# A change to a kernel

A Trainium2 kernel in raw Bass. Each change is traced through the code before it is run; then its result is given, and at the end why.

## The inputs

From the reference program:

~~~python
kernel_name = 'mk_cond_resid_d4_seqx_r2_c32cd9'
~~~

The reference program's inputs, by name, type and shape:

~~~text
x: float32 [2, 2048, 512]
cond_512: float32 [2, 256]
itok_BxS_0_999: int32 [2, 2048]
itok_BxS_0_4: int32 [2, 2048]
cond_64: float32 [2, 64]
fside_Bx32_0: float32 [2, 32]
mask_BxS_ik0: int32 [2, 2048]
L0_cond_k_aff_w: float32 [512, 256]
L0_cond_k_aff_b: float32 [512]
L0_cond_k_w: float32 [512, 512]
L0_cond_k_b: float32 [512]
L0_cond_o_aff_w: float32 [512, 256]
L0_cond_o_aff_b: float32 [512]
L0_cond_o_w: float32 [512, 512]
L0_cond_o_b: float32 [512]
L1_cond_W_dec: float32 [256, 15390]
L1_cond_b_dec: float32 [15390]
L1_cond_V: float32 [30, 512]
L2_cond_weight: float32 [512, 512]
L2_cond_bias: float32 [512]
L2_cond_affine_w: float32 [512, 256]
L2_cond_affine_b: float32 [512]
L3_cond_pw_g: float32 [500, 512]
L3_cond_pw_b: float32 [500, 512]
L3_cond_cp_g: float32 [5, 512]
L3_cond_cp_b: float32 [5, 512]
L3_cond_tm_g: float32 [5, 512]
L3_cond_tm_b: float32 [5, 512]
L3_cond_ms_g: float32 [3, 512]
L3_cond_ms_b: float32 [3, 512]
L3_cond_mem_W1: float32 [256, 512]
L3_cond_mem_b1: float32 [512]
L3_cond_mem_W2: float32 [512, 512]
L3_cond_mem_b2: float32 [512]
L3_cond_mem_g: float32 [512]
L3_cond_mem_be: float32 [512]
L3_cond_noi_W1: float32 [64, 512]
L3_cond_noi_b1: float32 [512]
L3_cond_noi_W2: float32 [512, 512]
L3_cond_noi_b2: float32 [512]
L3_cond_noi_g: float32 [512]
L3_cond_noi_be: float32 [512]
L3_cond_res_W1: float32 [32, 512]
L3_cond_res_b1: float32 [512]
L3_cond_res_W2: float32 [512, 512]
L3_cond_res_b2: float32 [512]
L3_cond_res_g: float32 [512]
L3_cond_res_be: float32 [512]
L3_cond_int_W1: float32 [3072, 512]
L3_cond_int_b1: float32 [512]
L3_cond_int_W2: float32 [512, 512]
L3_cond_int_b2: float32 [512]
L3_cond_int_g: float32 [512]
L3_cond_int_be: float32 [512]
L3_cond_aw: float32 [6]
~~~

## The kernel

This version passes the check below. Parts that the changes do not touch are left out, as marked.

~~~python
import numpy as np
import concourse.bass as bass
from concourse import mybir
from contextlib import ExitStack
F32 = mybir.dt.float32
F32R = mybir.dt.float32r
I32 = mybir.dt.int32
ALU = mybir.AluOpType
ACT = mybir.ActivationFunctionType
AX = mybir.AxisListType.X
B, N, F = 2, 2048, 512
P = 128
T = B * N // P
TB = N // P
C = F // P
# ... lines 16 to 19 left out
S = 256
# ... lines 21 to 27 left out
LOW = 32
RANK = 30
# ... lines 30 to 52 left out
def later(t, n):
    return t >= n
# ... lines 55 to 61 left out
def square_sums(nc, out, wsq, stsq):
    for o in range(C):
        for c in range(C):
            mm = nc.tensor.matmul(out[:, o, :], wsq[:, c, o * P:(o + 1) * P], stsq[:, c, :], start=c == 0, stop=c == C - 1)
    return mm
# ... lines 67 to 117 left out
def run_order(engine, attend, prepare, split, refine, lift=None, low_rank=None, chunk=None, begin=None, first_end=None):
    for kind, s in order(engine):
# ... lines 120 to 122 left out
        elif kind == "split":
            split(s)
        elif kind == "refine":
            refine(s, lambda o, s=s: 0 <= s - o < T)
        elif kind == "lift" and lift:
            lift(s)
        elif kind == "low_rank" and low_rank:
            low_rank(s)
        elif kind == "chunk" and chunk:
            chunk(0, s)
        elif kind == "begin" and begin:
            begin()
        elif kind == "first_end" and first_end:
            first_end(0, s)
SPLITS = ("x", "t", "s", "h", "out")
# ... lines 138 to 144 stand in the diff
    (wk_hi, wk_lo), (wo_hi, wo_lo) = A["W"]
    bc, mask_lr, mask_rr, bias_k, bias_o = A["bc"], A["mask_lr"], A["mask_rr"], A["bias_k"], A["bias_o"]
    x_in, xh, xl, kb, kt, k_diag, v, low_s, e, at, at_diag, om, oh, ol, xb = (
        A[n] for n in ("x_in", "xh", "xl", "kb", "kt", "k_diag", "v", "low", "e", "at", "at_diag", "om", "oh", "ol", "xb"))
    mx, total, rinv = A["mx"], A["total"], A["rinv"]
    cond_wide, u_row, u_got, u_t_room, v_rows, v_t, r_rows_room, a_buf, tab_part, fold = (
        A[n] for n in ("cond_wide", "u_row", "u_got", "u_t", "v_rows", "v_t", "r_rows", "a_buf", "tab_part", "fold"))
    u_t, r_rows = u_t_room[0:B * LOW, :], r_rows_room[0:B * LOW, :]
    aff, aff_bt, wsq, style2, stsq, vareps, minus_half, bias_t, last_w, last_b, last_u, last_m = (
        A[n] for n in ("aff2", "aff2_bt", "wsq2", "style2_t", "stsq2", "vareps2", "minus_half2", "bias2_t", "last_w", "last_b", "last_u", "last_m"))
    Wt, u_parts, v_parts, tab, tables = M["W"], M["u_parts"], M["v_parts"], M["tab"], M["tables"]
    scale2, bias2, bias1, codes, ids = (tables[n] for n in ("scale2", "bias2", "bias1", "codes", "ids"))
    half, xt, fh, fl, z, y, x3s, xn, h1, tt, ss, h, g_out, f2, o, path, comp, scal = (
        M[n] for n in ("half", "xt", "fh", "fl", "z", "y", "x3s", "xn", "h1", "tt", "ss", "h", "g_out", "f2", "o", "path", "comp", "scal"))
# ... lines 159 to 162 left out
    ones = v_t[:, :, :, :].rearrange("p c b k -> p (c b k)")[:, 0:P]
    pick, select, sq_wide, row_sums = A["pick"], A["select"], A["sq_wide"], u_row
    affs = (wsq[:, 0:2, :], wsq[:, 2:4, :])
# ... lines 166 to 168 left out
    mlp_w1 = (raw[0][:, 0:2, :], raw[0][0:64, 2, :], raw[0][0:32, 3, :])
    mlp_w2 = raw[1:4]
    mlp_h1, mlp_h2, mlp_t = xb[0], xb[2], u_got[:, 0:C * MLP_ROWS].rearrange("p (c r) -> p c r", c=C)
    vec_b1, vec_b2, vec_g, vec_be = a_buf[0], a_buf[1], u_t_room, r_rows_room
# ... lines 173 to 177 left out
    staged_raw = {"x": raw[0], "t": raw[1], "s": raw[2], "h": raw[3], "out": out_raw}
# ... lines 179 to 181 left out
    with ExitStack() as ctx:
        _, ps, sem = allocator(nc, ctx, sems)
        with ExitStack() as early:
# ... lines 185 to 191 left out
            ps_u = ps0("ps_u", [P, F])
            ps_x = ps0("ps_x", [P, F])
# ... lines 194 to 197 left out
        ps_z = ps("ps_z", [P, WIDE])
        ps_v2 = ps("ps_v2", [P, WIDE])
        ps_tab = ps_u
        ps_first = ps_x[:, 0:C * B].rearrange("p (c b) -> p c b", c=C)
        ps_pairs = ps_x[:, 0:2 * C * B].rearrange("p (c j b) -> p c j b", c=C, j=2)
        ps_h = ps_u
# ... lines 204 to 207 left out
        x3_turned = tp[0][:, :, :].rearrange("p c q -> p (c q)")
        ps_style = ps_x[:, 0:C * B].rearrange("p (c b) -> p c b", c=C)
        ps_last = ps_x[0:B * LOW, C * B:C * B + B]
# ... lines 211 to 217 stand in the diff
        wo_in = sem("wo_in")
        mlp1_in = sem("mlp1_in")
        mlp2_in = sem("mlp2_in")
# ... lines 221 to 243 left out
        r_step = sem("r_step")
        v_step = sem("v_step")
        demod2_step = sem("demod2_step")
# ... lines 247 to 273 left out
        u_stored = sem("u_stored")
# ... lines 275 to 278 left out
        raw_in = [sem(f"raw_in{i}") for i in range(4)]
        style_mm = sem("style2_mm")
        style_ready = sem("style2_ready")
# ... lines 282 to 284 left out
        const_ready = sem("const_ready")
        a_mm = sem("a_mm")
        a_sum_ready = sem("a_sum_ready")
        a_hi_ready = sem("a_hi_ready")
        a_lo_ready = sem("a_lo_ready")
        a_stored = [sem(f"a_stored{i}") for i in range(2)]
# ... lines 291 to 294 left out
        part_ready = sem("tab_part_ready")
# ... lines 296 to 307 left out
        u_done = sem("u_done")
# ... lines 309 to 342 left out
        def u_round(s):
            r, odd = divmod(s - U_AT, 2)
            return r, not odd and 0 <= r < ROUNDS
# ... lines 346 to 353 left out
        def _(sp):
# ... lines 355 to 379 left out
            def attend(s, has):
# ... lines 381 to 399 left out
                r, due = u_round(s - 1)
# ... lines 401 to 413 left out
            def prepare(s):
                if s == 0:
                    sp.dma_start(w_raw[1][:, :, :], I["w_o_t"].rearrange("(c p) f -> p c f", p=P)).then_inc(wo_in, 16)
                    sp.dma_start(table_at[0:MLP_ROWS, :], I["table_rows"]).then_inc(wo_in, 16)
                    for j, n in enumerate(MLPS):
                        sp.dma_start(mlp_w2[j][:, :, :], I[f"{n}_W2"].rearrange("(c p) f -> p c f", p=P)).then_inc(mlp2_in, 16)
                if s == 4:
                    sp.wait_ge(pads_zero, 4)
                    for b in range(B):
                        sp.dma_start(last_w[:, :, b, 0:RANK], I["dec_last_w"].rearrange("(c p) k -> p c k", p=P)).then_inc(small_in, 16)
                        sp.dma_start(last_b[b * LOW:b * LOW + RANK, :], I["dec_last_b"]).then_inc(small_in, 16)
# ... lines 425 to 428 left out
                if s == 6:
                    sp.wait_ge(pads_zero, 6)
                    for q in range(Q):
                        sp.dma_start(v_rows[LOW * q:LOW * q + RANK, :], I["V"]).then_inc(low_rows_in, 16)
                    for b in range(B):
                        sp.dma_start(tab_part[b * LOW:b * LOW + RANK, :], I["dec_bt"]).then_inc(low_rows_in, 16)
                if s == 16:
                    sp.wait_ge(dec_used, ROUNDS - 2)
                    sp.dma_start(raw[3][:, :, :], raw_source(I, "w_2_t")).then_inc(raw_in[3], 16)
                if s == 18:
                    sp.wait_ge(dec_used, ROUNDS - 1)
                    sp.dma_start(raw[0][:, :, :], raw_source(I, 2)).then_inc(raw_in[0], 16)
                if s == 19:
                    sp.dma_start(raw[1][:, :, :], raw_source(I, 3)).then_inc(raw_in[1], 16)
                if s == 21:
                    sp.wait_ge(dec_used, ROUNDS)
                    sp.dma_start(raw[2][:, :, :], raw_source(I, 0)).then_inc(raw_in[2], 16)
                    sp.wait_ge(u_stored, 16 * RANK)
                    sp.wait_ge(pads_zero, 7)
                    for b in range(B):
                        sp.dma_start(u_got[b * LOW:b * LOW + RANK, :], u_dram[:, b, :]).then_inc(u_back, 16)
                if s == 23:
                    sp.wait_ge(x_sum_ready, 2)
                    sp.dma_start(raw[1][:, :, :], raw_source(I, 4)).then_inc(raw_in[1], 16)
# ... lines 453 to 469 stand in the diff
                    sp.wait_ge(mix_step, nth(MIX, "turned", T))
                    sp.wait_ge(mix_step, nth(MIX, "styled", T))
# ... lines 472 to 492 left out
            def refine(s, has):
# ... lines 494 to 507 left out
                if k == 3 and g + 1 == SECOND:
                    for c in range(2):
                        sp.wait_ge(a_stored[c], 16 * 2)
                        sp.dma_start(a_stage[c][:, :], a_dram[:, c, :]).then_inc(a_back[c], 16)
# ... lines 512 to 532 left out
        def _(pe):
            pe.wait_ge(style_k_in, 16 * 3)
            styles_turned(nc, ps_first, affs[0], cond).then_inc(style_step, 1)
            def row_sum(wsq_):
                for c in range(C):
                    mm = nc.tensor.matmul(ps_x[LOW * c:LOW * c + LOW, :], sq_wide[:, c, :], wsq_[:, c, :], start=True, stop=True)
                return mm
            def column_sum():
                for c in range(C):
                    mm = nc.tensor.matmul(ps_first[:, c, :], row_sums[:, c * P:(c + 1) * P], pick[:, 0:B], start=True, stop=True)
                return mm
            def attend(s, has):
# ... lines 545 to 577 left out
                if has(0):
# ... lines 579 to 584 left out
                    for n, (x, w_, c) in enumerate(terms):
                        mm = nc.tensor.matmul(ps_k[:, :], x[:, c, :], w_[:, c, :], start=n == 0, stop=n == len(terms) - 1)
                    mm.then_inc(k_done, 1)
                if has_o(s):
                    n = s - O_AT
                    g, fo = divmod(n, G)
# ... lines 591 to 596 left out
                    product_turned(ps_o, slice(fo * P, (fo + 1) * P), (wo_hi, wo_lo), oh[g % 2], ol[g % 2]).then_inc(o_done, 1)
                r, due = u_round(s)
                if due:
# ... lines 600 to 604 left out
                    for c in range(S // P):
                        for g, k in ranks(r):
                            mm = nc.tensor.matmul(ps_u[D * g:D * g + D, :], cond_wide[:, c, :], dec(r, g)[:, c, :],
# ... lines 608 to 619 left out
            def table_product(item, n):
                held = raw[{2: 0, 3: 1, 0: 2, 4: 1, 5: 2, 1: 1}[item]]
                for c in range(C):
# ... lines 623 to 634 stand in the diff
                return mm
            def prepare(s):
                if s == -1:
                    pe.wait_ge(style_step, 3)
                    pe.wait_ge(square_ready[0], C)
                    row_sum(w_sq[0]).then_inc(squares_step, 1)
                    pe.wait_ge(consts_in, 16 * 4)
                    pe.wait_ge(squares_step, 2)
                    column_sum().then_inc(squares_step, 1)
# ... lines 644 to 654 left out
                if s == 1:
                    pe.wait_ge(aff_o_in, 16 * 3)
                    pe.wait_ge(squares_step, 4)
                    for j, weight in enumerate((affs[1], aff)):
                        for c in range(S // P):
                            at_row = LOW * (j * S // P + c)
                            mm = nc.tensor.matmul(ps_x[at_row:at_row + LOW, :], cond_wide[:, c, :], weight[:, c, :], start=True, stop=True)
# ... lines 662 to 665 left out
                if s == 2:
# ... lines 667 to 669 left out
                    for b in range(B):
                        nc.tensor.matmul(ps_style_o[b], select[:, b, :], row_sums[:, :], start=True, stop=True).then_inc(style_o_mm, 1)
                    for c in range(C):
                        mm = nc.tensor.matmul(ps_pairs[:, c, :, :], row_sums[:, c * P:(c + 1) * P], pick[:, B:3 * B], start=True, stop=True)
# ... lines 674 to 681 left out
                if s == 3:
                    pe.wait_ge(style_step, 9)
                    pe.wait_ge(square_ready[1], C)
                    row_sum(w_sq[1]).then_inc(squares_step, 1)
                    pe.wait_ge(wo_in, 16 * 2)
                    turn_rows(table_at, ps_rows_t).then_inc(rows_turned, 1)
                if s == 5:
                    pe.wait_ge(squares_step, 6)
                    column_sum().then_inc(squares_step, 1)
# ... lines 691 to 700 left out
                if s == 9:
                    pe.wait_ge(low_rows_in, 16 * 6)
                    pe.wait_ge(style_ready, 1)
                    for c in range(C):
                        mm = nc.tensor.transpose(ps_v_t[:, c, :], v_rows[0:LOW, c * P:(c + 1) * P], ident[0:LOW, 0:LOW])
                    mm.then_inc(v_step, 1)
                if s == 18:
# ... lines 708 to 714 stand in the diff
                    pe.wait_ge(u_row_ready, ROUNDS)
                    table_product(2, 0)
                if s == 21:
                    pe.wait_ge(raw_in[1], 16)
                    table_product(3, 1)
                if s == 23:
# ... lines 721 to 753 stand in the diff
                    nc.tensor.matmul(ps_x[0:TABLE, :], fold[:, :], tab_part[:, :], start=True, stop=True).then_inc(fold_step, 1)
            def split(n):
                pass
            def chunk(g, fo):
                n = C * g + fo
                cols = slice(fo * P, (fo + 1) * P)
# ... lines 760 to 766 left out
                nc.tensor.matmul(ps_v2[:, :], v_parts[:, cols], z[:, :], start=True, stop=True).then_inc(v_done, 1)
                if fo == 0 and g == SECOND:
                    pe.wait_ge(a_lo_ready, 2 * C)
                if later(n, 1):
                    pe.wait_ge(y_ready, n)
                else:
                    pe.wait_ge(k_step, nth(KEYS, "scaled", T))
                    pe.wait_ge(a_lo_ready, C)
                product_turned(ps_y, cols, Wt["2"], fh, fl).then_inc(l2_done, 1)
            def low_rank(g):
                pe.wait_ge(x1_lo_ready, g + 1)
# ... lines 778 to 784 stand in the diff
                        mm = nc.tensor.matmul(ps_z[:, :], u_parts[:, g // SECOND, j, :], x[:, j, :],
                                              start=n == 0 and j == 0, stop=n == 1 and j == C - 1)
                mm.then_inc(u_done, 1)
            def turn_x3(b):
                q, i = divmod(b, G)
# ... lines 790 to 792 left out
                else:
                    pe.wait_ge(softmax_step, nth(SOFTMAX, "low", T))
# ... lines 795 to 797 left out
            def x_product(c):
# ... lines 799 to 804 left out
                product(ps_3, "x3", Wt["x"], last=False).then_inc(l3x_done, 1)
# ... lines 806 to 874 left out
        def _(act):
# ... lines 876 to 885 left out
            def high_o(t):
# ... lines 887 to 893 left out
                nc.scalar.activation(oh[g % 2][:, :, j, :], ps_t[:, :, :], ACT.Copy).then_inc(oh_ready, 1)
            def attend(s, has):
                if has(5) and s != T + 4:
                    high_o(s - 5)
                if has(2):
# ... lines 899 to 902 left out
                    nc.scalar.activation(v[p][:, :, :], ps_vt[:, :, :], ACT.Copy).then_inc(v_ready, 1)
                if has(2):
                    t = s - 2
                    act.wait_ge(softmax_step, nth(SOFTMAX, "low", t + 1))
# ... lines 907 to 917 left out
                if has(-1):
# ... lines 919 to 922 left out
                    nc.scalar.activation(xh[:, :, :], x_in[t % 2][:, :, :], ACT.Copy).then_inc(xh_ready, 1)
# ... lines 924 to 927 left out
                        act.wait_ge(mixed, t)
                    diagonal(at_diag, at).then_inc(at_diag_ready, 1)
# ... lines 930 to 937 stand in the diff
                    else:
                        act.wait_ge(squares_step, 7)
                    nc.scalar.activation(u_row[:, :], ps_u[:, :], ACT.Copy).then_inc(u_row_ready, 1)
                if s == -1:
                    act.wait_ge(squares_step, 1)
                    nc.scalar.activation(row_sums[:, :], ps_x[:, :], ACT.Copy).then_inc(squares_step, 1)
                if s == 1:
                    act.wait_ge(style_step, 4)
                    act.wait_ge(squares_step, 3)
                    nc.scalar.activation(row_sums[:, :], ps_x[:, :], ACT.Copy).then_inc(style_step, 1)
                if s == 4:
                    act.wait_ge(squares_step, 5)
                    nc.scalar.activation(row_sums[:, :], ps_x[:, :], ACT.Copy).then_inc(squares_step, 1)
                if s == 0:
                    for b in range(B):
                        act.wait_ge(wide_mm, b + 1)
                        nc.scalar.activation(bc[:, DEMOD_K, b, :], ps_diag[b], ACT.Copy).then_inc(demod_bc_ready, 1)
# ... lines 955 to 960 left out
                    act.wait_ge(wo_in, 16 * 2)
                    split_high(1, s - 2)
# ... lines 963 to 976 stand in the diff
                    act.wait_ge(x_sum_ready, 3)
                    act.wait_ge(scores_done, T)
                    act.wait_ge(tab_used, 6)
                    nc.scalar.activation(w[:, :, :], raw[0][:, :, :], ACT.Copy).then_inc(w_hi_ready, 1)
                elif n == "t":
                    act.wait_ge(o_done, G * (GROUPS - 1))
                    act.wait_ge(raw_in[1], 16 * 3)
                    nc.scalar.activation(w[:, :, :], raw[1][:, :, :], ACT.Copy, scale=wv[:, 1:2]).then_inc(w_hi_ready, 1)
                elif n == "s":
                    act.wait_ge(o_done, T)
                    act.wait_ge(raw_in[2], 16 * 2)
                    nc.scalar.activation(w[:, :, :], raw[2][:, :, :], ACT.Copy, scale=wv[:, 5:6]).then_inc(w_hi_ready, 1)
                elif n == "h":
                    act.wait_ge(raw_in[3], 16 * 2)
                    act.wait_ge(w_lo_ready, 2)
                    nc.scalar.activation(w[:, :, :], raw[3][:, :, :], ACT.Copy, scale=wv[:, 0:1]).then_inc(w_hi_ready, 1)
                else:
                    act.wait_ge(out_raw_in, 16)
                    act.wait_ge(w_lo_ready, 4)
                    nc.scalar.activation(w[:, :, :], out_raw[:, :, :], ACT.Copy).then_inc(w_hi_ready, 1)
            def high(n, t, bank, used, count):
# ... lines 998 to 1002 left out
                nc.scalar.activation(hi[n][:, :, :], bank[:, :, :], ACT.Copy).then_inc(hi_ready[n], 1)
# ... lines 1004 to 1006 left out
            def second_high(j):
                act.wait_ge(a_back[j % 2], 16 * (j // 2 + 1))
                nc.scalar.activation(Wt["2"][0][:, j, :], a_stage[j % 2][:, :], ACT.Copy).then_inc(a_hi_ready, 1)
            def layer2_out(g, fo):
                n, b = C * g + fo, g // SECOND
                act.wait_ge(l2_done, n + 1)
                if later(n, 1):
# ... lines 1014 to 1020 stand in the diff
                act.wait_ge(x1_in[g % 2], 16 * (g // 2 + 1))
                if later(g, 1):
# ... lines 1023 to 1025 left out
                nc.scalar.activation(fh[:, :, :], xt[g % 2][:, :, :], ACT.Copy).then_inc(x1_hi_ready, 1)
# ... lines 1027 to 1029 left out
            def low_rank(g):
# ... lines 1031 to 1039 left out
                nc.scalar.activation(z[:, :], ps_z[:, :], ACT.Copy).then_inc(z_hi_ready, 1)
            def begin():
                act.wait_ge(x3_ready, C)
                act.wait_ge(a_stored[0], 16 * 2)
                act.wait_ge(a_stored[1], 16 * 2)
                nc.scalar.activation(hi["x3"][:, :, :], xt[0][:, :, 0:P], ACT.Copy).then_inc(hi_ready["x3"], 1)
# ... lines 1046 to 1091 left out
        def _(dve):
# ... lines 1093 to 1122 left out
            def attend(s, has):
# ... lines 1124 to 1148 left out
                if has(0):
# ... lines 1150 to 1154 left out
                    nc.vector.tensor_tensor(kb[:, :], ps_k[:, :], bc[:, DEMOD_K, s // TB, :], ALU.mult).then_inc(k_step, 1)
# ... lines 1156 to 1167 left out
                if has_o(s):
                    n = s - O_AT
                    g, fo = divmod(n, G)
# ... lines 1171 to 1175 left out
                    nc.vector.scalar_tensor_tensor(xb[n % 3][:, :], ps_o[:, :], demod_t[:, 1, fo, b:b + 1], xb[n % 3][:, :],
                                                   ALU.mult, ALU.add).then_inc(x1_ready, 1)
# ... lines 1178 to 1186 left out
                    nc.vector.transpose(om[:, :].rearrange("p (h a c) -> p h a c", h=H, c=2),
                                        ps_v[:, :, :, :].rearrange("p a h c -> p h a c")).then_inc(mix_step, 1)
                if s == T + 3:
# ... lines 1190 to 1207 stand in the diff
                if n == 0:
                    dve.wait_ge(aw_step, 6)
                for j, item in enumerate(((0, 1, 5), (2, 3, 4))[n]):
                    nc.vector.tensor_scalar(table_t[:, item, :, :], ps_rows_t[:, :, LOW * j:LOW * j + TABLE], wv[:, item:item + 1], None,
                                            ALU.mult).then_inc(table_ready, 1)
            def prepare(s):
                m = slice(0, MLP_ROWS)
                if s == -1:
# ... lines 1216 to 1219 left out
                    nc.vector.tensor_scalar(vareps_ko[:, 0, :, :], ps_first, 1e-8, None, ALU.add).then_inc(squares_step, 1)
# ... lines 1221 to 1223 left out
                if s == 0:
                    dve.wait_ge(ones_ready, 1)
                    for b in range(B):
                        nc.vector.tensor_scalar(select[:, b, :], ones, pick[:, B + b:B + b + 1], None, ALU.mult).then_inc(select_ready, 1)
                    dve.wait_ge(mlp_step, 1)
                    dve.wait_ge(vec_in, 16 * 6)
                    nc.vector.tensor_tensor(mlp_h1[m, :], ps_h[m, :], vec_b1[m, :], ALU.add).then_inc(mlp_step, 1)
# ... lines 1231 to 1233 left out
                if s == 1:
# ... lines 1235 to 1241 left out
                    nc.vector.tensor_scalar(wv[:, :], aw_exp[:, :], aw_inv[:, 0:1], None, ALU.mult).then_inc(aw_step, 1)
                if s == 2:
                    for b in range(B):
                        dve.wait_ge(style_o_mm, b + 1)
                        nc.vector.tensor_tensor(bc[:, STYLE_O, b, :], ps_style_o[b], aff_ob[:, :], ALU.add).then_inc(style_bc_ready, 1)
# ... lines 1247 to 1249 left out
                    nc.vector.scalar_tensor_tensor(style2[:, :, :], ps_pairs[:, :, 1, :], gain_s, aff_bt[:, :].unsqueeze(2).to_broadcast((P, C, B)),
                                                   ALU.mult, ALU.add).then_inc(style_step, 1)
                    dve.wait_ge(mlp_step, 6)
                    nc.vector.tensor_tensor(mlp_h2[m, :], ps_h[m, :], vec_b2[m, :], ALU.add).then_inc(mlp_step, 1)
# ... lines 1254 to 1258 left out
                    nc.vector.tensor_scalar(mlp_var[m, :], mlp_mv[m, 1:2], 1e-5, None, ALU.add).then_inc(mlp_step, 1)
                if s == 3:
                    table_rows_t(0)
                    dve.wait_ge(mlp_step, 11)
                    nc.vector.tensor_scalar(mlp_h2[m, :], mlp_h2[m, :], mlp_mv[m, 0:1], mlp_rstd[m, :], ALU.subtract, ALU.mult).then_inc(mlp_step, 1)
                if s == 4:
                    dve.wait_ge(mlp_step, 12)
                    nc.vector.tensor_tensor(mlp_h2[m, :], mlp_h2[m, :], vec_g[m, :], ALU.mult).then_inc(mlp_step, 1)
                if s == 5:
                    dve.wait_ge(mlp_step, 13)
                    nc.vector.tensor_tensor(mlp_h2[m, :], mlp_h2[m, :], vec_be[m, :], ALU.add).then_inc(mlp_step, 1)
                if 3 <= s < 3 + C:
                    split_low(1, s - 3)
                if s == 6:
                    dve.wait_ge(squares_step, 7)
                    nc.vector.tensor_scalar(vareps_ko[:, 1, :, :], ps_first, 1e-8, None, ALU.add).then_inc(squares_step, 1)
                if s == 7:
                    table_rows_t(1)
                if s == 8:
                    dve.wait_ge(style_mm, 1)
                    nc.vector.tensor_scalar(last_u[:, :], ps_last, last_b[:, 0:1], None, ALU.add).then_inc(style_ready, 1)
                    dve.wait_ge(style_ready, 1)
# ... lines 1281 to 1287 stand in the diff
                        nc.vector.tensor_tensor(v_t[:, :, b, :], ps_v_t, style2[:, :, b].unsqueeze(2).to_broadcast((P, C, LOW)),
                                                ALU.mult).then_inc(v_step, 1)
                if s == 11:
# ... lines 1291 to 1296 stand in the diff
                if s == 22:
                    dve.wait_ge(tab_used, 2)
                    dve.wait_ge(x_sum_ready, 1)
                    nc.vector.scalar_tensor_tensor(flat(raw[0]), flat(raw[1]), wv[:, 3:4], flat(raw[0]), ALU.mult, ALU.add).then_inc(x_sum_ready, 1)
                if s == 22:
                    dve.wait_ge(u_back, 16 * B)
                    nc.vector.tensor_tensor(u_t[:, :], u_got[0:B * LOW, :], tab_part[0:B * LOW, :], ALU.add).then_inc(u_step, 1)
                if s == 23:
# ... lines 1305 to 1307 left out
                            nc.vector.tensor_copy(u_parts[:, b, :, k * LOW:(k + 1) * LOW], ps_turned[:, :, b * LOW:(b + 1) * LOW]).then_inc(u_step, 1)
                    dve.wait_ge(u_step, 8)
# ... lines 1310 to 1335 stand in the diff
                    nc.vector.tensor_tensor(tab[LOW:LOW + TABLE, :], ps_x[0:TABLE, :], tab[0:TABLE, :].bitcast(F32), ALU.subtract).then_inc(fold_step, 1)
            def split(n):
                count = SPLITS.index(n) + 1
                dve.wait_ge(w_hi_ready, count)
                w_hi, w_lo = Wt[n]
# ... lines 1341 to 1344 left out
                if n in block_of:
                    item = block_of[n]
                    nc.vector.scalar_tensor_tensor(flat(w_lo), flat(staged_raw[n]), wv[:, item:item + 1], flat(w_hi).bitcast(F32),
                                                   ALU.mult, ALU.subtract).then_inc(w_lo_ready, 1)
                else:
                    nc.vector.tensor_tensor(flat(w_lo), flat(staged_raw[n]), flat(w_hi).bitcast(F32), ALU.subtract).then_inc(w_lo_ready, 1)
            def low(n, t, bank):
                dve.wait_ge(hi_ready[n], t + 1)
                nc.vector.tensor_tensor(lo[n][:, :, :], bank[:, :, :], hi[n][:, :, :].bitcast(F32), ALU.subtract).then_inc(lo_ready[n], 1)
            def moments(k, t, src):
# ... lines 1355 to 1364 left out
                nc.vector.tensor_scalar(var_eps[:, k:k + 1], mean_var[:, k, 1:2], 1e-5, None, ALU.add).then_inc(norm_step[k], 1)
            def shifts(k, t):
# ... lines 1367 to 1369 left out
                nc.vector.tensor_scalar(shift_n[:, k:k + 1], mean_var[:, k, 0:1], rstd[:, k:k + 1], -1.0, ALU.mult, ALU.mult).then_inc(norm_step[k], 1)
            def layer1_end(g, fo):
# ... lines 1372 to 1378 stand in the diff
                dve.wait_ge(a_hi_ready, C + j + 1)
                nc.vector.tensor_tensor(Wt["2"][1][:, j, :], a_stage[j % 2][:, :], Wt["2"][0][:, j, :].bitcast(F32),
                                        ALU.subtract).then_inc(a_lo_ready, 1)
            def layer2_end(g, fo):
# ... lines 1383 to 1387 left out
                nc.vector.tensor_tensor(xt[g % 2][:, fo, :], y[:, :], xt[g % 2][:, fo, :], ALU.add).then_inc(x3_ready, 1)
# ... lines 1389 to 1404 left out
            def x3_low(b):
                q, i = divmod(b, G)
# ... lines 1407 to 1409 left out
            def first_norm(b):
# ... lines 1411 to 1414 left out
                elif b >= 1:
# ... lines 1416 to 1474 left out
        def _(pool):
# ... lines 1476 to 1481 left out
            def attend(s, has):
# ... lines 1483 to 1495 left out
                if has_o(s):
# ... lines 1497 to 1499 left out
                    nc.gpsimd.tensor_scalar(xb[n % 3][:, :], xb[n % 3][:, :], bias_o[:, fo:fo + 1], None, ALU.add).then_inc(xb_ready, 1)
                if has(2):
                    t = s - 2
                    pool.wait_ge(softmax_step, nth(SOFTMAX, "rinv", t + 1))
                    nc.gpsimd.tensor_tensor(e[:, :, :], e[:, :, :], rinv[:, :].unsqueeze(2).to_broadcast((P, PR, D)),
                                            ALU.mult).then_inc(softmax_step, 1)
                if has(0):
# ... lines 1507 to 1509 left out
                    nc.gpsimd.tensor_tensor(kb[:, :], kb[:, :], bias_k[:, :], ALU.add).then_inc(k_step, 1)
            def prepare(s):
# ... lines 1512 to 1516 left out
                if s in (1, 2):
                    pool.wait_ge(wo_in, 16 * 2)
                    for c in range(2 * (s - 1), 2 * (s - 1) + 2):
                        nc.gpsimd.tensor_tensor(w_sq[1][:, c, :], w_raw[1][:, c, :], w_raw[1][:, c, :], ALU.mult).then_inc(square_ready[1], 1)
                if s == 2:
                    pool.wait_ge(mlp_step, 10)
                    nc.gpsimd.tensor_tensor(mlp_rstd[0:MLP_ROWS, :], mlp_var[0:MLP_ROWS, :], half[0:MLP_ROWS, :], ALU.pow).then_inc(mlp_step, 1)
# ... lines 1524 to 1536 left out
                    pool.wait_ge(mlp_step, 6)
                    nc.gpsimd.memset(u_got[:, :], 0.0).then_inc(pads_zero, 1)
                    nc.gpsimd.memset(tab[:, :].bitcast(F32), 0.0)
# ... lines 1540 to 1547 stand in the diff
            def power(k, t):
                pool.wait_ge(norm_step[k], nth(NORM, "var", t + 1))
                if later(t, 1):
                    pool.wait_ge(norm_step[k], nth(NORM, "shift", t))
                    pool.wait_ge(applied[k], t)
                nc.gpsimd.tensor_tensor(rstd[:, k:k + 1], var_eps[:, k:k + 1], half[:, :], ALU.pow).then_inc(norm_step[k], 1)
            def refine(s, has):
# ... lines 1555 to 1557 left out
                if has(2):
                    pool.wait_ge(fn_ready, f + 1)
                    nc.gpsimd.tensor_tensor(f2[:, :], f2[:, :], gain[:, :], ALU.mult).then_inc(fg_ready, 1)
                if has(-1):
# ... lines 1562 to 1565 left out
                    nc.gpsimd.tensor_tensor(h1[:, :], xn[:, :], path[:, 0:F], ALU.mult).then_inc(h1_ready, 1)
                    pool.wait_ge(h1_ready, b + 1)
                    nc.gpsimd.tensor_tensor(h1[:, :], h1[:, :], path[:, F:2 * F], ALU.add).then_inc(h1b_ready, 1)
# ... lines 1569 to 1573 left out
                    nc.gpsimd.tensor_tensor(tt[:, :], xn[:, :], comp[:, F:2 * F], ALU.mult).then_inc(t_ready, 1)
# ... lines 1575 to 1578 left out
                    nc.gpsimd.tensor_tensor(ss[:, :], xn[:, :], scal[:, :], ALU.mult).then_inc(s_ready, 1)
                if has(2):
# ... lines 1581 to 1584 left out
                    nc.gpsimd.tensor_tensor(o[:, :], f2[:, :], x3s[f % 4][:, :], ALU.add).then_inc(o_ready, 1)
# ... lines 1586 to 1613 left out
def program(nc, I, out):
    x1_dram = nc.dram_tensor("x1_dram", (GROUPS, P, C, WIDE), F32, kind="Internal").ap()
    u_dram = nc.dram_tensor("u_dram", (RANK, B, F), F32, kind="Internal").ap()
    a_dram = nc.dram_tensor("a_dram", (P, C, F), F32, kind="Internal").ap()
    with ExitStack() as ctx:
# ... lines 1619 to 1625 left out
        tables = {n: sb(n, [P, C, B]) for n in ("scale2", "bias2", "bias1")}
        tables |= {"codes": sb("codes", [2 * LOW, 1]), "ids": sb("ids", [P, 3, T], I32)}
        A, M = {}, {}
# ... lines 1629 to 1648 left out
        Wt = {"2": [sb(f"w2_{part}", [P, C, F], F32R) for part in ("high", "low")]}
# ... lines 1650 to 1799 left out
    I = {k: nc.dram_tensor(f"in_{k}", a.shape, mybir.dt.from_np(a.dtype), kind="ExternalInput").ap() for k, a in arrays.items()}
# ... lines 1801 to 1804 left out
~~~

## The check

Each version is built for the chip and then run in the instruction-level simulator with its race detector on. The run must end, and the outputs must be finite and agree with the reference within bounds. A version can fail by a data race, a semaphore race, a deadlock, NaN or inf, wrong values, a read of memory that it has not written, or a refusal by the build. The simulator fills memory that was never written with NaN and refuses most reads of bytes that still belong to an earlier tile. The race detector takes semaphore waits and drains, with what follows from them, as order. Queue order serves between TensorE's matmuls and transposes, except in the row-tile case below; on another engine it does not order a compute instruction's write after an earlier compute instruction's read, whatever the distance. It also counts as data races, when nothing orders them, two engines on one PSUM bank and 32-partition quadrant, reads included; two matmuls from different row tiles of one tiling mode into one bank and quadrant; and two Pool instructions in which different Q7 cores both read or both write the same 16 partitions, the cores being counted from each operand's start partition. A wait on an engine's compute instruction covers its earlier compute instructions. Most reads of SBUF or PSUM bytes last written under another tensor's name are refused, padding included.

## Change 1, to the kernel above

~~~diff
--- before.py
+++ after.py
@@ -138,7 +138,9 @@
 def body(nc, sems, I, A, M, ident, cond, style_t, demod_t, wv, table_t, u_dram, a_dram, x1_dram, out):
     out_tiles = out.rearrange("(t p) f -> t p f", p=P)
     U_AT, ROUNDS = 5, -(-RANK // Q)
+    U_END = U_AT + 2 * (ROUNDS - 1)
     O_AT = 2 * G
+    FOLD_AT = T - 3
     SECOND = GROUPS // B
     gain_s = 1.0 / float(np.sqrt(S))
     raw = A["raw"]
@@ -211,7 +213,7 @@
         ps_turned = ps_x[:, 0:C * B * LOW].rearrange("p (c k) -> p c k", c=C)
         ps_v_t = ps_x[:, 0:C * LOW].rearrange("p (c k) -> p c k", c=C)
         ps_demod = ps_x[:, 0:C * B].rearrange("p (c b) -> p c b", c=C)
-        ps_bias = ps_x[:, 0:2 * C * B].rearrange("p (n c b) -> p n c b", n=2, c=C)
+        ps_bias = ps_x[:, C * B:3 * C * B].rearrange("p (n c b) -> p n c b", n=2, c=C)
         style_k_in = sem("style_k_in")
         aff_o_in = sem("aff_o_in")
         wk_in = [sem(f"wk_in{c}") for c in range(C)]
@@ -453,17 +455,17 @@
                 if s == 24:
                     sp.wait_ge(tab_used, 3)
                     sp.dma_start(raw[2][:, :, :], raw_source(I, 5)).then_inc(raw_in[2], 16)
-                if s == 31:
+                if s == 29:
                     sp.wait_ge(part_ready, 1)
                     sp.dma_start(tab_part[TABLE:TABLE + 1, :], I["int_b1"].rearrange("(a f) -> a f", a=1)).then_inc(tab_row_in, 16)
-                if s == 27:
+                if s == 26:
                     sp.wait_ge(x_sum_ready, 3)
                     sp.wait_ge(tab_used, 4)
                     sp.dma_start(raw[1][:, :, :], raw_source(I, 1)).then_inc(raw_in[1], 16)
-                if T - 1 <= s < T + 3:
-                    n = s - (T - 1)
-                    sp.wait_ge(a_sum_ready, C + n + 1)
-                    sp.dma_start(a_dram[:, n, :], a_buf[n % 2][:, :]).then_inc(a_stored[n % 2], 16)
+                if FOLD_AT <= s < FOLD_AT + C:
+                    n = s - FOLD_AT
+                    sp.wait_ge(a_sum_ready, 2 * n + 1)
+                    sp.dma_start(a_dram[:, n, :], a_buf[1][:, :]).then_inc(a_stored[n % 2], 16)
                 if s == T + 2:
                     sp.dma_start(raw[3][:, :, :], raw_source(I, 0)).then_inc(raw_in[3], 16)
                 if s == T + 4:
@@ -623,12 +625,19 @@
                     mm = nc.tensor.matmul(ps_tab[LOW * c:LOW * c + TABLE, :], table_t[:, item, c, :], held[:, c, :],
                                           start=n == 0, stop=n == 5)
                 mm.then_inc(tab_used, 1)
-            def fold_product(n):
-                b, c = divmod(n, C)
-                low = slice(b * LOW, (b + 1) * LOW)
-                if later(n, 1):
-                    pe.wait_ge(a_sum_ready, n)
-                nc.tensor.matmul(ps_x[:, :], u_t[low, c * P:(c + 1) * P], r_rows[low, :], start=True, stop=True).then_inc(a_mm, 1)
+            def fold_products(c):
+                if later(c, 1):
+                    pe.wait_ge(a_sum_ready, 2 * c)
+                else:
+                    pe.wait_ge(const_ready, 2)
+                    pe.wait_ge(part_ready, 1)
+                for half in range(2):
+                    cols = slice(half * F // 2, (half + 1) * F // 2)
+                    for b, bank in enumerate((ps_x, ps_u)):
+                        low = slice(b * LOW, (b + 1) * LOW)
+                        mm = nc.tensor.matmul(bank[:, cols], u_t[low, c * P:(c + 1) * P], r_rows[low, cols], start=True, stop=True)
+                        if half == 1:
+                            mm.then_inc(a_mm, 1)
             def turn_rows(src, out_ps):
                 for c in range(C):
                     mm = nc.tensor.transpose(out_ps[:, c, :], src[0:MLP_ROWS, c * P:(c + 1) * P], ident[0:MLP_ROWS, 0:MLP_ROWS])
@@ -708,7 +717,8 @@
                     pe.wait_ge(raw_in[3], 16)
                     pe.wait_ge(v_step, 3)
                     for c in range(C):
-                        mm = nc.tensor.matmul(ps_x[0:B * LOW, :], v_t[:, c, :, :], raw[3][:, c, :], start=c == 0, stop=c == C - 1)
+                        half = slice(B * LOW * (c % 2), B * LOW * (c % 2 + 1))
+                        mm = nc.tensor.matmul(ps_x[half, :], v_t[:, c, :, :], raw[3][:, c, :], start=c < 2, stop=c >= 2)
                     mm.then_inc(r_step, 1)
                 if s == 20:
                     pe.wait_ge(raw_in[0], 16)
@@ -721,33 +731,33 @@
                     pe.wait_ge(raw_in[2], 16)
                     table_product(0, 2)
                     pe.wait_ge(u_step, 1)
-                    pe.wait_ge(r_step, 2)
+                    pe.wait_ge(r_step, 3)
                     for c in range(C):
                         mm = nc.tensor.transpose(ps_turned[:, c, :], u_t[:, c * P:(c + 1) * P], ident[0:B * LOW, 0:B * LOW])
                     mm.then_inc(u_step, 1)
                 if s == 24:
+                    pe.wait_ge(raw_in[1], 16 * 2)
+                    table_product(4, 3)
                     pe.wait_ge(u_step, 10)
                     pe.wait_ge(wsq_ready, 1)
-                    square_sums(nc, ps_demod, wsq, stsq).then_inc(demod2_step, 1)
-                if s == 25:
-                    pe.wait_ge(raw_in[1], 16 * 2)
-                    table_product(4, 3)
+                    pe.wait_ge(style_ready, 4)
+                    row_sum(wsq).then_inc(demod2_step, 1)
+                if s == 26:
+                    pe.wait_ge(raw_in[2], 16 * 2)
+                    table_product(5, 4)
                     pe.wait_ge(demod2_step, 2)
+                    column_sum().then_inc(demod2_step, 1)
                     for c in range(C):
                         nc.tensor.matmul(ps_bias[:, 0, c, :], v_rows[0:LOW, c * P:(c + 1) * P], last_u[0:LOW, :], start=True, stop=True)
                     for c in range(C):
                         mm = nc.tensor.matmul(ps_bias[:, 1, c, :], r_rows[:, c * P:(c + 1) * P], last_m[:, :], start=True, stop=True)
                     mm.then_inc(bias_mm, 1)
-                if s == 26:
-                    pe.wait_ge(raw_in[2], 16 * 2)
-                    table_product(5, 4)
-                    pe.wait_ge(const_ready, 2)
-                if 26 <= s < 26 + 2 * C:
-                    fold_product(s - 26)
-                if s == 29:
+                if FOLD_AT <= s < FOLD_AT + C:
+                    fold_products(s - FOLD_AT)
+                if s == 27:
                     pe.wait_ge(raw_in[1], 16 * 3)
                     table_product(1, 5)
-                if s == 26 + 2 * C:
+                if s == FOLD_AT + C:
                     pe.wait_ge(part_ready, 1)
                     pe.wait_ge(tab_row_in, 16)
                     pe.wait_ge(a_sum_ready, 2 * C)
@@ -778,7 +788,7 @@
                 if later(g, 1):
                     pe.wait_ge(z_ready, g)
                 else:
-                    pe.wait_ge(part_ready, 1)
+                    pe.wait_ge(a_sum_ready, 2 * C - 1)
                     pe.wait_ge(u_step, 10)
                 for n, x in enumerate((fh, fl)):
                     for j in range(C):
@@ -930,8 +940,8 @@
                 if s == T + 3:
                     high_o(T - 1)
             def prepare(s):
-                r, due = u_round(s - 1)
-                if due:
+                r, due = u_round(s if s == U_END else s - 1)
+                if due and s <= U_END:
                     act.wait_ge(dec_used, r + 1)
                     if later(r, 1):
                         act.wait_ge(u_stored, 16 * Q * r)
@@ -963,14 +973,18 @@
                 if s == 19:
                     act.wait_ge(r_step, 1)
                     nc.scalar.activation(r_rows[:, :], ps_x[0:B * LOW, :], ACT.Copy).then_inc(r_step, 1)
-                if s == 30:
+                if s == 25:
+                    act.wait_ge(demod2_step, 1)
+                    act.wait_ge(u_stored, 16 * RANK)
+                    nc.scalar.activation(row_sums[:, :], ps_x[:, :], ACT.Copy).then_inc(demod2_step, 1)
+                if s == 28:
                     act.wait_ge(u_step, 1)
                     act.wait_ge(tab_used, 6)
                     nc.scalar.activation(tab_part[:, :], ps_tab[:, :], ACT.Copy).then_inc(part_ready, 1)
-                if 27 <= s <= 30:
-                    c = s - 27
-                    act.wait_ge(a_sum_ready, c + 1)
-                    nc.scalar.activation(Wt["2"][0][:, c, :], a_buf[c % 2][:, :], ACT.Copy).then_inc(a_hi_ready, 1)
+                if FOLD_AT < s <= FOLD_AT + C:
+                    c = s - FOLD_AT - 1
+                    act.wait_ge(a_sum_ready, 2 * (c + 1))
+                    nc.scalar.activation(Wt["2"][0][:, c, :], a_buf[0][:, :], ACT.Copy).then_inc(a_hi_ready, 1)
             def split(n):
                 w = Wt[n][0]
                 if n == "x":
@@ -1014,7 +1028,7 @@
                     act.wait_ge(x3_ready, n)
                 else:
                     act.wait_ge(fold_step, 1)
-                    act.wait_ge(const_ready, 3)
+                    act.wait_ge(const_ready, 4)
                 nc.scalar.activation(y[:, :], ps_y[:, :], ACT.Identity, bias=bias2[:, fo, b:b + 1],
                                      scale=scale2[:, fo, b:b + 1]).then_inc(y_ready, 1)
             def lift(g):
@@ -1190,18 +1204,16 @@
                     low_o(T - 1)
             def fold_low(c):
                 dve.wait_ge(a_hi_ready, c + 1)
-                nc.vector.tensor_tensor(Wt["2"][1][:, c, :], a_buf[c % 2][:, :], Wt["2"][0][:, c, :].bitcast(F32),
+                nc.vector.tensor_tensor(Wt["2"][1][:, c, :], a_buf[0][:, :], Wt["2"][0][:, c, :].bitcast(F32),
                                         ALU.subtract).then_inc(a_lo_ready, 1)
-            def fold_sum(n):
-                b, c = divmod(n, C)
-                dve.wait_ge(a_mm, n + 1)
-                if C <= n < C + 2:
-                    dve.wait_ge(a_lo_ready, n - 1)
-                if n >= C + 2:
-                    dve.wait_ge(a_stored[n % 2], 16)
-                elif n >= 2:
-                    dve.wait_ge(a_lo_ready, n - 1)
-                nc.vector.scalar_tensor_tensor(a_buf[n % 2][:, :], raw[3][:, c, :], style2[:, c, b:b + 1], ps_x[:, :],
+            def fold_sum(b, c):
+                dve.wait_ge(a_mm, 2 * c + b + 1)
+                if later(c, 1):
+                    if b == 0:
+                        dve.wait_ge(a_lo_ready, c)
+                    else:
+                        dve.wait_ge(a_stored[(c - 1) % 2], 16 * ((c + 1) // 2))
+                nc.vector.scalar_tensor_tensor(a_buf[b][:, :], raw[3][:, c, :], style2[:, c, b:b + 1], (ps_x, ps_u)[b][:, :],
                                                ALU.mult, ALU.add).then_inc(a_sum_ready, 1)
             def table_rows_t(n):
                 dve.wait_ge(rows_turned, n + 1)
@@ -1281,7 +1293,7 @@
                     for b in range(B):
                         rows = slice(b * LOW, (b + 1) * LOW)
                         nc.vector.tensor_copy(last_m[rows, b:b + 1], last_u[rows, b:b + 1]).then_inc(style_ready, 1)
-                    nc.vector.tensor_tensor(stsq[:, :, :], style2[:, :, :], style2[:, :, :], ALU.mult).then_inc(style_ready, 1)
+                    nc.vector.tensor_tensor(sq_wide[:, :, 0:B], style2[:, :, :], style2[:, :, :], ALU.mult).then_inc(style_ready, 1)
                 if s == 10:
                     dve.wait_ge(v_step, 1)
                     for b in range(B):
@@ -1291,6 +1303,9 @@
                     nc.vector.tensor_copy(v_parts[:, :], v_rows[:, :]).then_inc(v_split, 1)
                     dve.wait_ge(v_split, 1)
                     nc.vector.tensor_tensor(v_parts[64:96, :], v_rows[64:96, :], v_parts[64:96, :].bitcast(F32), ALU.subtract).then_inc(v_split, 1)
+                if s == 20:
+                    dve.wait_ge(r_step, 2)
+                    nc.vector.tensor_tensor(r_rows[:, :], ps_x[B * LOW:2 * B * LOW, :], r_rows[:, :], ALU.add).then_inc(r_step, 1)
                 if s == 21:
                     dve.wait_ge(tab_used, 1)
                     nc.vector.tensor_scalar(flat(raw[0]), flat(raw[0]), wv[:, 2:3], None, ALU.mult).then_inc(x_sum_ready, 1)
@@ -1310,26 +1325,30 @@
                     for b in range(B):
                         nc.vector.tensor_tensor(u_parts[:, b, :, 3 * LOW:4 * LOW], ps_turned[:, :, b * LOW:(b + 1) * LOW],
                                                 u_parts[:, b, :, 0:LOW].bitcast(F32), ALU.subtract).then_inc(u_step, 1)
-                if s == 24:
-                    dve.wait_ge(demod2_step, 1)
-                    nc.vector.tensor_scalar(vareps[:, :, :], ps_demod, 1e-8, None, ALU.add).then_inc(demod2_step, 1)
-                if s == 26:
+                if s == 25:
                     dve.wait_ge(tab_used, 4)
                     dve.wait_ge(x_sum_ready, 2)
                     nc.vector.scalar_tensor_tensor(flat(raw[0]), flat(raw[1]), wv[:, 4:5], flat(raw[0]), ALU.mult, ALU.add).then_inc(x_sum_ready, 1)
-                if s == 26:
+                if s == 27:
+                    dve.wait_ge(demod2_step, 3)
+                    nc.vector.tensor_scalar(vareps[:, :, :], ps_first, 1e-8, None, ALU.add).then_inc(demod2_step, 1)
                     dve.wait_ge(bias_mm, 1)
                     nc.vector.tensor_copy(bias1[:, :, :], ps_bias[:, 0, :, :]).then_inc(const_ready, 1)
-                    dve.wait_ge(demod2_step, 3)
-                    nc.vector.tensor_tensor(bias2[:, :, :], ps_bias[:, 1, :, :], scale2[:, :, :], ALU.mult).then_inc(const_ready, 1)
+                    nc.vector.tensor_copy(bias2[:, :, :], ps_bias[:, 1, :, :]).then_inc(const_ready, 1)
+                if s == 28:
+                    dve.wait_ge(demod2_step, 5)
                     dve.wait_ge(const_ready, 2)
+                    nc.vector.tensor_tensor(bias2[:, :, :], bias2[:, :, :], scale2[:, :, :], ALU.mult).then_inc(const_ready, 1)
+                    dve.wait_ge(const_ready, 3)
                     nc.vector.tensor_tensor(bias2[:, :, :], bias2[:, :, :], bias_t[:, :].unsqueeze(2).to_broadcast((P, C, B)),
                                             ALU.add).then_inc(const_ready, 1)
-                if 26 <= s < 26 + 2 * C:
-                    fold_sum(s - 26)
-                if 27 <= s <= 30:
-                    fold_low(s - 27)
-                if s == 26 + 2 * C:
+                if FOLD_AT <= s < FOLD_AT + C:
+                    fold_sum(1, s - FOLD_AT)
+                if FOLD_AT < s <= FOLD_AT + C:
+                    fold_low(s - FOLD_AT - 1)
+                if FOLD_AT <= s < FOLD_AT + C:
+                    fold_sum(0, s - FOLD_AT)
+                if s == FOLD_AT + C:
                     dve.wait_ge(fold_step, 1)
                     nc.vector.tensor_copy(tab[0:TABLE, :], ps_x[0:TABLE, :]).then_inc(fold_step, 1)
                     dve.wait_ge(fold_step, 2)
@@ -1372,7 +1391,7 @@
                 n, b = C * g + fo, g // SECOND
                 dve.wait_ge(v_done, n + 1)
                 if n == 0:
-                    dve.wait_ge(const_ready, 3)
+                    dve.wait_ge(const_ready, 4)
                 nc.vector.scalar_tensor_tensor(xt[g % 2][:, fo, :], ps_v2[:, :], bias1[:, fo, b:b + 1], xt[g % 2][:, fo, :],
                                                ALU.add, ALU.add).then_inc(x2_ready, 1)
             def second_low(j):
@@ -1540,8 +1559,8 @@
                 if s == 20:
                     pool.wait_ge(raw_in[3], 16)
                     nc.gpsimd.tensor_tensor(wsq[:, :, :], raw[3][:, :, :], raw[3][:, :, :], ALU.mult).then_inc(wsq_ready, 1)
-                if s == 25:
-                    pool.wait_ge(demod2_step, 2)
+                if s == 27:
+                    pool.wait_ge(demod2_step, 4)
                     nc.gpsimd.tensor_tensor(scale2[:, :, :], vareps[:, :, :], minus_half[:, :, :], ALU.pow).then_inc(demod2_step, 1)
             def split(n):
                 pass
~~~

### Trace

1. Hunks, in order.
 - Constants: U_END, FOLD_AT.
 - ps_bias moves to columns C*B:3*C*B of ps_x.
 - SP: tab_part row DMA at 29, raw[1] reload at 26, a_dram stores at FOLD_AT on, only from a_buf[1].
 - PE: fold_products writes ps_x and ps_u in column halves. The r product is split over two partition halves. The style-2 squares go through row_sum/column_sum. Table products move to 24, 26, 27. low_rank(0) now waits for a_sum_ready in place of part_ready.
 - ACT: last u_row copy at U_END, new row_sums copy at 25, tab_part at 28, a_hi split at 30..33, const_ready 4.
 - DVE: fold_low, fold_sum, sq_wide, r_rows add at 20, vareps and biases at 27 and 28.
 - Pool: scale2 at 27.

2. Numbers. T=32, C=4, F=512, FOLD_AT=29. Pairing table_product and row tiles of 32 with 128 partitions gives Q=4, so ROUNDS=8 and U_END=5+14=19. In `u_round(s if s == U_END else s - 1)`, s=18 gives round 6, s=19 gives round 7, and s=20 gives round 7 again but `s <= U_END` blocks it. There are eight copies, so `u_row_ready, ROUNDS` is met. At s=19 ACT waits dec_used 8, from PE attend(19), and u_stored 16*28, from SP's earlier rounds. Whether attend precedes prepare inside a step is left out; with attend first there is no cycle.

3. The r product. c=0 and 2 go to partitions 0:64, c=1 and 3 to 64:128, with `start=c < 2, stop=c >= 2`. Could the second start clear the first group's bits? By the Trainium skill's PSUM page a zero region is one bank times the written quadrants, so the halves are independent. r_step: PE 1, ACT copy 2, DVE add waits 2 and gives 3, PE at 23 waits 3 before overwriting ps_x. The DVE add takes one PSUM input and one SBUF input, so the rule against two PSUM inputs and the quadrant rule for two SBUF inputs are both untouched.

4. Is sq_wide free when DVE squares style2 into it at 8? Its last shown reader is row_sum at PE s=3; DVE at 6 waited squares_step 7, which is PE's column_sum at 5 and later on that queue. That closes it. PE at 24 waits style_ready 4: last_u 1, last_m 2 and 3, squares 4. The other sq_wide columns were already read by the earlier row_sum calls.

5. demod2_step. row_sum at 24 gives 1 (after u_step 10, so ps_turned has been read); ACT at 25 waits 1 and `u_stored, 16 * RANK`, so overwriting u_row is ordered after its DMAs, and gives 2; column_sum at 26 gives 3; vareps 4; Pool 5; bias2 at 28 waits 5. The counts agree.

6. At 27 DVE waits only demod2_step 3, then reads ps_first in ps_x, while PE goes on from column_sum to ps_bias in the same bank. The bias_mm wait comes after vareps. Is that a bank conflict? DVE's step is one later than PE's. DVE's attend handles ps_k at has(0), true at 26 and 27. With attend first, DVE attend(27) consumes ps_k from PE attend(27), issued after PE prepare(26); with prepare first, DVE attend(26) consumes PE attend(26), also after it. The `k_done` wait lines are left out, but kb reads a fresh ps_k each tile, so such a wait must be there, and a wait on PE covers its earlier instructions. The conflict is ordered by that.

7. ps_first is columns 0:8 and ps_bias 8:24, disjoint. Each bias matmul is a complete start/stop write, so clearing the bank's bits loses nothing. const_ready: bias1 1, bias2 copy 2, multiply 3, add 4; the two printed consumers now wait 4.

8. Table chain. PE 24 uses item 4 after raw_in[1] 32 (SP 23); DVE 25 adds it after tab_used 4, giving x_sum_ready 3; SP 26 waits that and reloads raw[1] to 48; PE 27 uses it, tab_used 6; ACT 28 reads ps_tab. PE 26 takes item 5 after tab_used 5's predecessor chain and raw_in[2] 32. Correction of that wording: the load itself waits tab_used 3 on SP at 24. No cycle.

9. fold_products(0) waits const_ready 2 and part_ready 1, so ps_x and ps_u have both been read. Per c there are four matmuls; b=0 is row tile 0 into ps_x, b=1 row tile 32 into ps_u. Do two row tiles meet in one bank? No: each keeps its bank. a_mm becomes 2c+1 for ps_x, 2c+2 for ps_u, both after the second half. The second half's start clears bits, not data.

10. DVE at 29: fold_sum(1,0) waits a_mm 2, then fold_sum(0,0). At 30: fold_sum(1,1) waits a_stored[0] 16; fold_low(0) waits a_hi_ready 1 (ACT at a_sum_ready 2); fold_sum(0,1) waits a_lo_ready 1. c=2 waits a_stored[1] 16, c=3 waits a_stored[0] 32. SP stores at a_sum_ready 1, 3, 5, 7, all b=1 sums. PE c waits a_sum_ready 2c, so neither bank is overwritten before its read. Last trip: step 33 does fold_low(3); PE at 33 waits a_sum_ready 8 before the fold matmul.

11. ps_u belongs to the early stack, and ps_z is allocated outside it, so ps_z can reuse ps_u's bank. low_rank now waits a_sum_ready 7, the last ps_u read. PE must reach it after step 32; the order is left out, but the later phase already needs work from the old step 34, and the fold now ends at 33.

12. A wait lost: SP's old last store at s=34 waited a_sum_ready 8 just before `sp.dma_start(raw[3]...)` at T+2. Now SP's last is 7, and the eighth sum, fold_sum(0,3) at 32, reads raw[3][:, 3, :]. Does anything else order it? SP attend(33) and (34) are left out. O products run to step 39 there with xb in three slots, so an x1 store on SP waiting x1_ready of DVE step 33 would cover it; the printed lines neither show nor exclude that. This is the weakest point.

13. Weighing. Counts, banks, row tiles and buffer turns all close on printed lines. The riskiest new accesses are the vareps read beside ps_bias, ordered by the per-tile ps_k dependency a step apart, and the raw[3] reload, whose order rests on SP's per-tile waits. No certain fault was found; the forecast is a pass, with a data race on raw[3] the likeliest failure.

Verdict before the run: it passes the check (chance of passing: 66 in 100).

### Result

The version passed the check. It also gave the right result on a Trainium2 chip.

## Why change 1 passed

A near version failed with a data race:

~~~text
PsumBankConflict: PSUM bank conflict (core 0): DVE READ(ps_u) and the earlier PE WRITE(ps_z) both use PSUM bank 6, partitions 0-31, and nothing orders them: the earlier instruction is PE instruction #2186 and engine DVE is only synchronized with PE instructions through #2178.
Prior Instruction I-3215 :  PE Matmult out=[dt.float32@ps_z_set:[[512, 128], [1, 512]]] in=[dt.float32r@fl_set+1536:[[2048, 128], [1, 512]], dt.float32r@u_parts_set+384:[[1024, 128], [1, 128]]] start_tensor_calc=False stop_tensor_calc=True tile_size=(128, 128) tile_position=(0, 0)  update:S[u_done]++1
[cut]
~~~

From that version to this one:

~~~diff
--- before.py
+++ after.py
@@ -141,5 +141,5 @@
     U_END = U_AT + 2 * (ROUNDS - 1)
     O_AT = 2 * G
-    FOLD_AT = T - 2
+    FOLD_AT = T - 3
     SECOND = GROUPS // B
     gain_s = 1.0 / float(np.sqrt(S))
@@ -456,5 +456,5 @@
                     sp.wait_ge(tab_used, 3)
                     sp.dma_start(raw[2][:, :, :], raw_source(I, 5)).then_inc(raw_in[2], 16)
-                if s == 30:
+                if s == 29:
                     sp.wait_ge(part_ready, 1)
                     sp.dma_start(tab_part[TABLE:TABLE + 1, :], I["int_b1"].rearrange("(a f) -> a f", a=1)).then_inc(tab_row_in, 16)
@@ -463,6 +463,6 @@
                     sp.wait_ge(tab_used, 4)
                     sp.dma_start(raw[1][:, :, :], raw_source(I, 1)).then_inc(raw_in[1], 16)
-                if T - 1 <= s < T + 3:
-                    n = s - (T - 1)
+                if FOLD_AT <= s < FOLD_AT + C:
+                    n = s - FOLD_AT
                     sp.wait_ge(a_sum_ready, 2 * n + 1)
                     sp.dma_start(a_dram[:, n, :], a_buf[1][:, :]).then_inc(a_stored[n % 2], 16)
@@ -755,5 +755,5 @@
                 if FOLD_AT <= s < FOLD_AT + C:
                     fold_products(s - FOLD_AT)
-                if s == 28:
+                if s == 27:
                     pe.wait_ge(raw_in[1], 16 * 3)
                     table_product(1, 5)
@@ -789,5 +789,5 @@
                     pe.wait_ge(z_ready, g)
                 else:
-                    pe.wait_ge(part_ready, 1)
+                    pe.wait_ge(a_sum_ready, 2 * C - 1)
                     pe.wait_ge(u_step, 10)
                 for n, x in enumerate((fh, fl)):
@@ -978,5 +978,5 @@
                     act.wait_ge(u_stored, 16 * RANK)
                     nc.scalar.activation(row_sums[:, :], ps_x[:, :], ACT.Copy).then_inc(demod2_step, 1)
-                if s == 29:
+                if s == 28:
                     act.wait_ge(u_step, 1)
                     act.wait_ge(tab_used, 6)
~~~

The weakest place is the bank that `ps_z` takes over. The message says that `ps_u` and `ps_z` both use PSUM bank 6. In the kernel before the change, the fold summed from `ps_x` alone, so the last early read of `ps_u` was the `tab_part` copy (`ps_tab = ps_u`), and `pe.wait_ge(part_ready, 1)` covered it.

The fold now also writes `ps_u`, and DVE reads it in `fold_sum(1, c)` after `part_ready`. The near version kept the old wait. Its write is #2186, with `stop_tensor_calc=True` on `fl`, the last of the eight `low_rank` matmuls. DVE was ordered only through #2178, likely the last `ps_u` fold product. The unnamed read is therefore likely `fold_sum(1, 3)`.

Here `low_rank(0)` does `pe.wait_ge(a_sum_ready, 2 * C - 1)`. Each c adds its b=1 sum first, so count 7 is `fold_sum(1, 3)`, the last fold read of `ps_u`. The rule is in the message and in the Trainium skill's PSUM page: two engines may not be on one bank and 32-partition quadrant at once, reads included. The near version on a chip: not run.

The trace in hindsight. The forecast was right. Step 11 decided it: it saw that `ps_z` can reuse the bank of `ps_u` and that `low_rank` waits for a_sum_ready 7, "the last ps_u read". Two sentences do not hold against the page. Step 1 says that the table products move to 24, 26 and 27, while the product of item 5 was at 26 already. Step 13 says that counts, banks, row tiles and buffer turns all close on printed lines, while the bank order of step 6 and the `raw[3]` reload of step 12 do not. Step 13 named other accesses as riskiest, though the near version failed at step 11's place. Step 2 inferred Q. Steps 2 and 6 rested on left-out step order, step 6 also on an unseen `k_done` wait, step 11 on the unseen place of `low_rank`, and step 12 on unseen SP waits. The pass settles in the simulator that the `vareps` read and the `raw[3]` reload are ordered, and that `low_rank` does not deadlock.

To carry over. When a change gives an early PSUM buffer a later reader, find the tensor that next takes its bank and check that its first writer waits for the new last read, counting increments in the order in which the engine issues them.
